# A change to a kernel

A Trainium2 kernel in Tile for eight cores. Each change is traced through the code before it is run; then its result is given, and at the end why.

## The inputs

From the reference program:

~~~python
kernel_name = 'mk_adj_resnorm_d4_adj_r2_e7fe7d'
~~~

The reference program's inputs, by name, type and shape, before any split over the cores:

~~~text
x: bfloat16 [2048, 256]
adj: bfloat16 [2048, 2048]
L0_gnn_W_sa: bfloat16 [256, 256]
L0_gnn_a_sa: bfloat16 [1, 512]
L0_gnn_W_gcnb: bfloat16 [256, 256]
L0_gnn_b_gcnb: bfloat16 [256]
L0_gnn_Wa: bfloat16 [1, 512]
L0_gnn_ba: bfloat16 [1]
L0_gnn_Wb: bfloat16 [1, 512]
L0_gnn_bb: bfloat16 [1]
L1_gnn_W: bfloat16 [8, 256, 32]
L1_gnn_b: bfloat16 [8, 32]
L2_gnn_W: bfloat16 [256, 256]
L2_gnn_b: bfloat16 [256]
L3_gnn_W: bfloat16 [256, 256]
L3_gnn_b: bfloat16 [256]
~~~

## The kernel

This version passes the check below.

~~~python
from concourse import bass, mybir
from concourse.masks import make_identity
BF = mybir.dt.bfloat16
F32 = mybir.dt.float32
ALU = mybir.AluOpType
ACT = mybir.ActivationFunctionType
ENG = mybir.EngineType
C8 = ("core_a", "core_b", "hbm")
EPS = 1e-5
CC = 0.01 / 0.99
def input_shard_spec():
    return {"x": (C8, None), "adj": (C8, None)}
def kernel(tc, ins, outs):
    nc = tc.nc
    ins = {k: v[:] for k, v in ins.items()}
    out = outs[0]
    groups = [list(range(8))]
    with tc.sbuf_pool(name="sb", bufs=1) as sb, tc.psum_pool(name="ps", bufs=1) as ps:
        def S(shape, dt, name, **kw):
            return sb.tile(shape, dt, name=name, **kw)
        xg0 = [S([128, 8, 256], BF, f"xg0_{t}") for t in range(2)]
        srg = S([128, 8, 4], F32, "srg")
        xg = [[S([128, 8, 256], BF, f"xg_{l}_{t}") for t in range(2)] for l in range(4)]
        sg = [[S([128, 8, 1], F32, f"sg_{l}_{t}") for t in range(2)] for l in range(3)]
        shared = [a[:] for p in sg for a in p] + [a[:] for a in xg0] + [srg[:]] + [a[:] for p in xg for a in p]
        ones = S([128, 128], BF, "ones")
        nc.vector.memset(ones[:], 1.0)
        nc.scalar.preload_act_table_set("exp_and_others")
        epst = S([128, 1], F32, "epst")
        nc.vector.memset(epst[:], EPS)
        dge = S([128, 1], F32, "dge")
        nc.vector.memset(dge[:], 1e-8)
        mhalf = S([128, 1], F32, "mhalf")
        nc.vector.memset(mhalf[:], -0.5)
        x_own = S([128, 2, 256], BF, "x_own")
        nc.sync.dma_start(out=x_own[:], in_=ins["x"].rearrange("(t p) d -> p t d", p=128))
        wsa = S([128, 2, 256], BF, "wsa")
        nc.sync.dma_start(out=wsa[:], in_=ins["L0_gnn_W_sa"].rearrange("(h p) e -> p h e", p=128))
        a_row = S([1, 512], BF, "a_row")
        nc.scalar.dma_start(out=a_row[:], in_=ins["L0_gnn_a_sa"])
        wrow = S([8, 128], BF, "wrow")
        adjn = [S([128, 2, 512], BF, f"adjn{g}") for g in range(4)]
        adj_v = ins["adj"].rearrange("(t p) m -> p t m", p=128)
        def adj_ld(eng, g):
            eng.dma_start(out=adjn[g][:], in_=adj_v[:, :, g * 512 : (g + 1) * 512])
        adj_ld(nc.sync, 0)
        adj_ld(nc.sync, 1)
        adj_ld(nc.sync, 2)
        bab = S([128, 2], BF, "bab")
        babf = S([128, 2], F32, "babf")
        wg = S([128, 2, 258], BF, "wg")
        bg = S([128, 256], BF, "bg")
        w1 = S([128, 2, 256], BF, "w1")
        w2n = S([128, 2, 256], BF, "w2n")
        w3n = S([128, 2, 256], BF, "w3n")
        b1 = S([128, 256], BF, "b1")
        b2 = S([128, 256], BF, "b2")
        b3 = S([128, 256], BF, "b3")
        ident = S([128, 128], BF, "ident")
        make_identity(nc, ident[:])
        EN = {ENG.PE, ENG.DVE, ENG.Activation, ENG.Pool, ENG.SP}
        with tc.collective(replica_groups=groups, shared_outs=shared, sems=17) as cc, tc.manual_schedule(engines=EN):
            sems = list(cc.sems)
            def bcast(i, dst, src, pat):
                inc = cc.remote_dma_broadcast_einops(dst, src, remote_sem=sems[i], repeat=pat)
                cc.wait_inc(sems[i], inc, acquire=[dst])
            dmy = ps.tile([128, 512], F32, name="dmy", tag="dmy", bufs=1)
            def warm(n, dst=dmy):
                for _ in range(n):
                    nc.tensor.matmul(dst[:], lhsT=ones[:, 0:128], rhs=ones[:, 0:1].to_broadcast([128, 512]), start=True, stop=True, skip_group_check=True)
            def PT(shape, dt, name, tag, bufs):
                return ps.tile(shape, dt, name=name, tag=tag, bufs=bufs)
            aT = S([128, 16, 256], BF, "aT")
            tps = []
            def adj_t(g):
                tp = PT([128, 4, 256], BF, "tp", "tp", 2)
                tps.append(tp)
                for j in range(4):
                    for t in range(2):
                        nc.tensor.transpose(tp[:, j, t * 128 : (t + 1) * 128], adjn[g][:, t, j * 128 : (j + 1) * 128], ident[:])
            def adj_c(eng, g):
                (nc.scalar.copy if eng else nc.vector.tensor_copy)(aT[:, g * 4 : g * 4 + 4, :], tps[g][:])
            warm(5)
            a_ps = PT([128, 512], F32, "a_ps", "y", 2)
            nc.tensor.matmul(a_ps[:], lhsT=ones[0:1, 0:128], rhs=a_row[:], start=True, stop=True)
            xT_ps = PT([128, 2, 256], BF, "xT_ps", "acc1", 1)
            for t in range(2):
                for h in range(2):
                    nc.tensor.transpose(xT_ps[:, h, t * 128 : (t + 1) * 128], x_own[:, t, h * 128 : (h + 1) * 128], ident[:])
            xT = S([128, 2, 256], BF, "xT")
            nc.scalar.copy(xT[:], xT_ps[:])
            bcast(1, xg0[0][:], x_own[:, 0, :], "R p d -> S p R d")
            vf = S([128, 2, 2], F32, "vf")
            junk = S([128, 256], F32, "junk")
            vc = S([128, 2, 1], BF, "vc")
            vl = S([128, 2, 128], BF, "vl")
            def vec(s):
                for h in range(2):
                    nc.vector.scalar_tensor_tensor(
                        out=junk[:], in0=wsa[:, h, :], scalar=1.0, in1=a_ps[:, (1 - s) * 256 : (2 - s) * 256],
                        op0=ALU.mult, op1=ALU.mult, accum_out=vf[:, h, s : s + 1],
                    )
            vec(0)
            nc.vector.tensor_copy(vc[:], vf[:, :, 0:1])
            warm(1)
            adj_t(0)
            sr_ps = PT([128, 2], F32, "sr_ps", "y", 2)
            k = 0
            for t in range(2):
                for h in range(2):
                    nc.tensor.matmul(sr_ps[:, t : t + 1], lhsT=xT[:, h, t * 128 : (t + 1) * 128], rhs=vc[:, h, :], start=(k == 0), stop=(k == 3), skip_group_check=True)
                    k += 1
            sr = S([128, 2, 2], F32, "sr")
            nc.scalar.activation(sr[:, 1, :], sr_ps[:], ACT.Exp, scale=-0.01)
            nc.scalar.activation(sr[:, 0, :], sr_ps[:], ACT.Copy, scale=-1.0)
            adj_ld(nc.scalar, 3)
            bcast(0, srg[:], sr[:].rearrange("p a t -> p (a t)"), "R p f -> S p R f")
            bcast(2, xg0[1][:], x_own[:, 1, :], "R p d -> S p R d")
            nc.gpsimd.memset(wrow[0:1, 0:1], 0.0)
            nc.sync.dma_start(out=wrow[0:4, :], in_=ins["L0_gnn_Wa"].rearrange("o (k p) -> (o k) p", p=128))
            nc.sync.dma_start(out=wrow[4:8, :], in_=ins["L0_gnn_Wb"].rearrange("o (k p) -> (o k) p", p=128))
            nc.sync.dma_start(out=wg[:, :, 0:256], in_=ins["L0_gnn_W_gcnb"].rearrange("(h p) e -> p h e", p=128))
            nc.sync.dma_start(out=bg[:], in_=ins["L0_gnn_b_gcnb"].partition_broadcast(128))
            nc.sync.dma_start(out=bab[:, 0:1], in_=ins["L0_gnn_ba"].partition_broadcast(128))
            nc.sync.dma_start(out=bab[:, 1:2], in_=ins["L0_gnn_bb"].partition_broadcast(128))
            for h in range(2):
                nc.sync.dma_start(out=w1[:, h].rearrange("p (h e) -> p h e", h=8), in_=ins["L1_gnn_W"].rearrange("h (k p) e -> k p h e", p=128)[h])
            nc.sync.dma_start(out=b1[:], in_=ins["L1_gnn_b"].rearrange("h e -> (h e)").partition_broadcast(128))
            nc.sync.dma_start(out=w2n[:], in_=ins["L2_gnn_W"].rearrange("(h p) e -> p h e", p=128))
            nc.sync.dma_start(out=w3n[:], in_=ins["L3_gnn_W"].rearrange("(h p) e -> p h e", p=128))
            nc.sync.dma_start(out=b2[:], in_=ins["L2_gnn_b"].partition_broadcast(128))
            nc.sync.dma_start(out=b3[:], in_=ins["L3_gnn_b"].partition_broadcast(128))
            vec(1)
            adj_c(0, 0)
            for h in range(2):
                nc.vector.tensor_scalar(vl[:, h, :], ones[:, 0:128], vf[:, h, 1:2], None, op0=ALU.mult)
            adj_t(1)
            adj_c(1, 1)
            sl_ps = PT([128, 256], F32, "sl_ps", "sl", 1)
            for h in range(2):
                nc.tensor.matmul(sl_ps[:], lhsT=vl[:, h, :], rhs=xT[:, h, :], start=(h == 0), stop=(h == 1))
            accA = [PT([128, 264], F32, f"accA{t}", f"acc{t}", 1) for t in range(2)]
            lhs0 = lambda kk: xg0[kk // 8][:, kk % 8, :]
            def mm(acc, lhs, rhsT, t, ks, first, last):
                for i, (kk, c) in enumerate(ks):
                    for h in range(2):
                        nc.tensor.matmul(
                            acc[:, h * 128 : (h + 1) * 128], lhsT=lhs(kk)[:, h * 128 : (h + 1) * 128], rhs=rhsT[:, c, t * 128 : (t + 1) * 128],
                            start=(first and i == 0 and h == 0), stop=(last and i == len(ks) - 1 and h == 1), skip_group_check=True,
                        )
            KS = [[(t2 * 8 + r, r * 2 + t2) for r in range(8)] for t2 in range(2)]
            for t in range(2):
                mm(accA[t], lhs0, aT, t, KS[0][:2], True, False)
            for t in range(2):
                mm(accA[t], lhs0, aT, t, KS[0][2:4], False, False)
            adj_t(2)
            for t in range(2):
                mm(accA[t], lhs0, aT, t, KS[1][:4], False, False)
            dg_ps = PT([128, 4], F32, "dg_ps", "dmy", 1)
            def degrees(a, b):
                for kk in range(a, b):
                    for t in range(2):
                        nc.tensor.matmul(
                            dg_ps[:, t : t + 1], lhsT=aT[:, kk, t * 128 : (t + 1) * 128], rhs=ones[:, 0:1],
                            start=(t == 0 and kk == 0), stop=False, skip_group_check=True,
                        )
            degrees(0, 8)
            adj_t(3)
            wr_ps = PT([128, 8], BF, "wr_ps", "y", 2)
            nc.tensor.transpose(wr_ps[:], wrow[:], ident[0:8, 0:8])
            vx = S([128, 2, 3], BF, "vx")
            tab = S([128, 2, 2], F32, "tab")
            epn = S([128, 2], F32, "epn")
            eT = S([128, 16, 256], BF, "eT")
            qm = S([128, 16, 256], BF, "qm")
            ex = S([128, 16, 256], BF, "ex")
            def e_exp(g):
                for kk in range(g * 4, g * 4 + 4):
                    nc.scalar.activation(ex[:, kk, :], sl_ps[:], ACT.Exp, scale=-0.99, bias=srg[:, kk // 2, kk % 2 : kk % 2 + 1])
            def e_qm(g):
                for kk in range(g * 4, g * 4 + 4):
                    nc.vector.tensor_scalar(qm[:, kk, :], aT[:, kk, :], 0.0, srg[:, kk // 2, 2 + kk % 2 : 3 + kk % 2], op0=ALU.not_equal, op1=ALU.mult)
            def e_min(g):
                a, b = g * 4, g * 4 + 4
                nc.vector.tensor_tensor(eT[:, a:b, :], ex[:, a:b, :], qm[:, a:b, :], op=ALU.min)
            for g in range(4):
                e_exp(g)
            e_qm(0)
            adj_c(0, 2)
            e_qm(1)
            e_qm(2)
            adj_c(0, 3)
            wrs = S([128, 8], BF, "wrs")
            nc.vector.tensor_copy(wrs[:], wr_ps[:])
            wv = wrs[:].rearrange("p (w k) -> p k w", w=2)
            for h in range(2):
                nc.gpsimd.tensor_copy(vx[:, h, 0:2], wv[:, 2 + h])
                nc.gpsimd.tensor_copy(wg[:, h, 256:258], wv[:, h])
            nc.gpsimd.tensor_copy(vx[:, :, 2:3], vf[:, :, 1:2])
            nc.gpsimd.tensor_copy(babf[:], bab[:])
            e_min(1)
            e_min(0)
            for t in range(2):
                mm(accA[t], lhs0, aT, t, KS[0][4:6] + KS[1][4:6], False, False)
            for t in range(2):
                mm(accA[t], lhs0, aT, t, KS[0][6:] + KS[1][6:], False, True)
            def evac(eng, acc, name):
                s = S([128, 256], BF, name, tag="accs", bufs=4)
                if eng == 0:
                    nc.vector.tensor_copy(s[:], acc[:, 0:256])
                else:
                    nc.scalar.copy(s[:], acc[:, 0:256])
                return s
            KN = [(t2 * 8 + r, r * 2 + t2) for r in range(8) for t2 in range(2)]
            sm_ps = PT([128, 2, 3], F32, "sm_ps", "y", 2)
            k = 0
            for t in range(2):
                for h in range(2):
                    nc.tensor.matmul(sm_ps[:, t, :], lhsT=xT[:, h, t * 128 : (t + 1) * 128], rhs=vx[:, h, :], start=(k == 0), stop=(k == 3), skip_group_check=True)
                    k += 1
            sA = [evac(t, accA[t], f"sA{t}") for t in range(2)]
            e_qm(3)
            nc.vector.tensor_tensor(tab[:], sm_ps[:, :, 0:2], babf[:].unsqueeze(1).to_broadcast([128, 2, 2]), op=ALU.add)
            nc.scalar.activation(epn[:], sm_ps[:, :, 2], ACT.Exp, scale=0.01)
            e_min(2)
            e_min(3)
            dgm = S([128, 4], F32, "dgm")
            deg = dgm[:, 0:2]
            bst = S([128, 6], F32, "bst")
            bmv = S([128, 2], F32, "bmv")
            epd = S([128, 2], F32, "epd")
            nc.gpsimd.tensor_scalar(epn[:], epn[:], EPS, None, op0=ALU.mult)
            tb = S([128, 2, 256], F32, "tb")
            att = S([128, 2, 2], F32, "att")
            cst = S([128, 2, 2], F32, "cst")
            rc0 = S([128, 2], F32, "rc0")
            yb = [None, None]
            def post_a(t):
                yb[t] = PT([128, 258], F32, f"yb{t}", "y", 2)
                for h in range(2):
                    nc.tensor.matmul(yb[t][:], lhsT=sA[t][:, h * 128 : (h + 1) * 128], rhs=wg[:, h, :], start=(h == 0), stop=False, skip_group_check=True)
                nc.tensor.matmul(yb[t][:, 0:256], lhsT=ident[:], rhs=bg[:], start=False, stop=True, skip_group_check=True)
            def gate():
                for t in range(2):
                    nc.vector.tensor_tensor(cst[:, t, :], yb[t][:, 256:258], tab[:, t, :], op=ALU.add)
                w_mean(0, 0, 0)
                nc.scalar.activation(att[:], cst[:], ACT.Tanh, scale=0.5)
                nc.vector.tensor_scalar(cst[:], att[:], 0.5, 0.5, op0=ALU.mult, op1=ALU.add)
                nc.vector.reciprocal(rc0[:], cst[:, :, 0])
            def tbs(t):
                nc.scalar.activation(tb[:, t, :], yb[t][:, 0:256], ACT.Copy, scale=cst[:, t, 1:2])
            wn = [w2n, w3n]
            wnc = [S([128, 2, 256], BF, f"wnc{i}") for i in range(2)]
            wst = S([128, 4, 6], F32, "wst")
            wmv = S([128, 4, 2], F32, "wmv")
            def w_mean(step, i, h):
                j = 2 * i + h
                if step == 0:
                    nc.vector.bn_stats(wst[:, j, :], wn[i][:, h, :])
                elif step == 1:
                    nc.vector.bn_aggr(wmv[:, j, :], wst[:, j, :])
                else:
                    (nc.vector if i else nc.gpsimd).tensor_scalar(wnc[i][:, h, :], wn[i][:, h, :], wmv[:, j, 0:1], None, op0=ALU.subtract)
            accE = [PT([128, 264], F32, f"accE{t}", f"acc{t}", 1) for t in range(2)]
            mm(accE[0], lhs0, eT, 0, KN[:8], True, False)
            post_a(0)
            post_a(1)
            gate()
            tbs(0)
            w_mean(0, 0, 1)
            w_mean(0, 1, 0)
            mm(accE[0], lhs0, eT, 0, KN[8:], False, True)
            sE = [None, None]
            sE[0] = evac(1, accE[0], "sE0")
            tbs(1)
            dn_ps = PT([128, 2], F32, "dn_ps", "tp", 2)
            ca = S([128, 2], F32, "ca")
            def den(t):
                for kk, c in KN:
                    nc.tensor.matmul(dn_ps[:, t : t + 1], lhsT=eT[:, c, t * 128 : (t + 1) * 128], rhs=ones[:, 0:1], start=(t == 0 and c == 0), stop=(t == 1 and c == 15), skip_group_check=True)
                nc.vector.tensor_scalar(ca[:, t : t + 1], dn_ps[:, t : t + 1], epn[:, t : t + 1], rc0[:, t : t + 1], op0=ALU.add, op1=ALU.mult)
                if t == 0:
                    w_mean(1, 0, 0)
                    w_mean(1, 0, 1)
                nc.vector.reciprocal(ca[:, t : t + 1], ca[:, t : t + 1])
            den(0)
            w_mean(2, 0, 0)
            mm(accE[1], lhs0, eT, 1, KN[:2], True, False)
            ya = [None, None]
            z = [S([128, 256], F32, f"z{t}") for t in range(2)]
            th = [S([128, 256], F32, f"th{t}") for t in range(2)]
            u0 = [S([128, 256], BF, f"u0_{t}") for t in range(2)]
            def send(l, t, u):
                bcast(3 + 2 * l + t, xg[l][t][:], u[:], "R p d -> S p R d")
            def send_s(l, t, sc):
                bcast(11 + 2 * l + t, sg[l][t][:], sc[:], "R p f -> S p R f")
            onesd = S([128, 128], BF, "onesd")
            nc.gpsimd.memset(onesd[:], -1.0 / 256)
            w1c = S([128, 2, 256], BF, "w1c")
            wT = [S([128, 2, 256], BF, f"wT{i}") for i in range(2)]
            wp = PT([128, 2, 2, 256], BF, "wp", "sl", 1)
            def w_t(i):
                for oh in range(2):
                    for ih in range(2):
                        nc.tensor.transpose(wp[:, i, ih, oh * 128 : (oh + 1) * 128], wnc[i][:, oh, ih * 128 : (ih + 1) * 128], ident[:])
            dst_wc = []
            def center(src, dst, tag, bufs):
                wc = PT([128, 2, 256], F32, "wc", tag, bufs)
                dst_wc.append((dst, wc))
                for h in range(2):
                    nc.tensor.matmul(wc[:, h, :], lhsT=ident[:], rhs=src(h), start=(h == 0), stop=False, skip_group_check=True)
                    for h2 in range(2):
                        nc.tensor.matmul(wc[:, h, :], lhsT=onesd[:], rhs=src(h2), start=False, stop=(h == 1 and h2 == 1), skip_group_check=True)
            lnd = S([128, 2], F32, "lnd")
            lpd = S([128, 2], F32, "lpd")
            sqd = S([128, 2], F32, "sqd")
            def post_e(t):
                ya[t] = PT([128, 256], F32, f"ya{t}", "y", 2)
                for h in range(2):
                    nc.tensor.matmul(ya[t][:], lhsT=sE[t][:, h * 128 : (h + 1) * 128], rhs=wsa[:, h, :], start=(h == 0), stop=(h == 1))
                nc.vector.scalar_tensor_tensor(out=z[t][:], in0=ya[t][:], scalar=ca[:, t : t + 1], in1=tb[:, t, :], op0=ALU.mult, op1=ALU.add)
                nc.scalar.activation(th[t][:], z[t][:], ACT.Tanh, scale=0.5)
            def ln0(t):
                nc.vector.scalar_tensor_tensor(out=u0[t][:], in0=th[t][:], scalar=0.5, in1=x_own[:, t, :], op0=ALU.mult, op1=ALU.add)
                send(0, t, u0[t])
            mv = [[S([128, 2], F32, f"mv{l}_{t}") for t in range(2)] for l in range(4)]
            rs = [[S([128, 1], F32, f"rs{l}_{t}") for t in range(2)] for l in range(4)]
            aS = [S([128, 8, 256], BF, f"aS{t}") for t in range(2)]
            def sc_pool(l, t, r, n):
                hs = slice(n * 128, (n + 1) * 128)
                nc.gpsimd.tensor_scalar(aS[t][:, r, hs], aT[:, 2 * r + t, hs], sg[l - 1][t][:, r, :], None, op0=ALU.mult)
            def sc1(l, t, r):
                if l != 2 and (t, r) == (1, 6):
                    for n in range(2 if l == 3 else 1):
                        sc_pool(l, t, r, n)
                elif r % 4 == 3:
                    nc.scalar.activation(aS[t][:, r, :], aT[:, 2 * r + t, :], ACT.Copy, scale=sg[l - 1][t][:, r, :])
                else:
                    nc.vector.tensor_scalar(aS[t][:, r, :], aT[:, 2 * r + t, :], sg[l - 1][t][:, r, :], None, op0=ALU.mult)
            def scale_a(l, t, ra, rb):
                for r in range(ra, rb):
                    sc1(l, t, r)
            def stats(l, t, src):
                st = S([128, 6], F32, f"st{l}_{t}")
                nc.vector.bn_stats(st[:], src)
                if l in (0, 2) and t == 1:
                    sc1(l + 1, 0, 1 - l // 2)
                nc.vector.bn_aggr(mv[l][t][:], st[:])
            def rstd0(t):
                vv = S([128, 1], F32, f"vv{t}")
                if t == 0:
                    nc.vector.tensor_scalar(vv[:], mv[0][t][:, 1:2], EPS, None, op0=ALU.add)
                    nc.gpsimd.tensor_tensor(rs[0][t][:], vv[:], mhalf[:], op=ALU.pow)
                else:
                    nc.scalar.activation(vv[:], mv[0][t][:, 1:2], ACT.Ln, bias=epst[:])
                    nc.scalar.activation(rs[0][t][:], vv[:], ACT.Exp, scale=-0.5)
                send_s(0, t, rs[0][t])
            post_e(0)
            w_mean(0, 1, 1)
            w_mean(1, 1, 0)
            w_mean(1, 1, 1)
            mm(accE[1], lhs0, eT, 1, KN[2:], False, True)
            ln0(0)
            sE[1] = evac(1, accE[1], "sE1")
            stats(0, 0, u0[0][:])
            den(1)
            rstd0(0)
            w_mean(2, 0, 1)
            post_e(1)
            w_mean(2, 1, 0)
            w_mean(2, 1, 1)
            ln0(1)
            sc1(1, 0, 0)
            nc.scalar.preload_act_table_set("natural_log_exp_and_others")
            stats(0, 1, u0[1][:])
            rstd0(1)
            center(lambda h: w1[:, h, :], w1c, "tp", 2)
            degrees(8, 16)
            for ih in range(2):
                for oh in range(2):
                    nc.tensor.matmul(
                        dg_ps[:, 2 + ih : 3 + ih], lhsT=wnc[1][:, oh, ih * 128 : (ih + 1) * 128], rhs=onesd[:, 0:1],
                        start=False, stop=(ih == 1 and oh == 1), skip_group_check=True,
                    )
            w_t(1)
            bb = [[b1, b1], [S([128, 256], F32, f"bb2_{t}") for t in range(2)], [S([128, 256], F32, f"bb3_{t}") for t in range(2)]]
            def neg_mean(eng, t):
                eng.tensor_scalar(nmr[t][:], mv[2][t][:, 0:1], rsl[t][:], -1.0, op0=ALU.mult, op1=ALU.mult)
            nmr = [S([128, 1], F32, f"nmr{t}") for t in range(2)]
            def resid(l, t, u, sc, split=False):
                tmp = S([128, 256], F32, f"tmp{l}_{t}")
                if l == 3:
                    nc.scalar.activation(tmp[:], u, ACT.Identity, scale=sc[:], bias=nmr[t][:])
                else:
                    nc.vector.tensor_scalar(tmp[:], u, mv[l - 1][t][:, 0:1], sc[:], op0=ALU.subtract, op1=ALU.mult)
                return tmp if split else resid_b(l, t, tmp)
            def resid_b(l, t, tmp):
                rr = S([128, 256], BF, f"r{l}_{t}")
                nc.gpsimd.tensor_tensor(rr[:], tmp[:], bb[l - 1][t][:], op=ALU.add)
                return rr
            uu, rsl = u0, rs[0]
            for l in range(1, 4):
                cur = xg[l - 1]
                yprev = y if l > 1 else None
                acc = [PT([128, 264], F32, f"acc{l}_{t}", f"acc{t}", 1) for t in range(2)]
                y = [PT([128, 256], F32, f"yy{l}_{t}", "y", 2) for t in range(2)] if l < 3 else [a[:, 0:256] for a in acc]
                def mml(n, t, rs_, first, last):
                    for i, r in enumerate(rs_):
                        if l == 3:
                            nc.tensor.matmul(
                                y[n], lhsT=aS[t][:, r, n * 128 : (n + 1) * 128], rhs=cur[t][:, r, :],
                                start=(first and i == 0), stop=(last and i == len(rs_) - 1), skip_group_check=True,
                            )
                            continue
                        for h in range(2):
                            nc.tensor.matmul(
                                acc[n][:, h * 128 : (h + 1) * 128], lhsT=cur[t][:, r, h * 128 : (h + 1) * 128], rhs=aS[t][:, r, n * 128 : (n + 1) * 128],
                                start=(first and i == 0 and h == 0), stop=(last and i == len(rs_) - 1 and h == 1), skip_group_check=True,
                            )
                RO = [0, 1, 2, 4, 5, 6, 3, 7]
                rr = [None, None]
                scale_a(l, 0, (2, 0, 1)[l - 1], 8)
                src = [v[:] for v in uu] if l < 3 else [v[:] for v in yprev]
                if l < 3:
                    rr[0] = resid(l, 0, src[0], rsl[0], split=(l == 1))
                else:
                    rr[0] = rr3
                    neg_mean(nc.vector, 1)
                if l == 1:
                    w_t(0)
                    nc.vector.tensor_copy(wT[0][:], wp[:, 0])
                scale_a(l, 1, 0, 8)
                if l == 1:
                    rr[0] = resid_b(l, 0, rr[0])
                    sc_pool(l, 1, 6, 1)
                    nc.scalar.copy(w1c[:], dst_wc[0][1][:])
                if l != 2:
                    rr[1] = resid(l, 1, src[1], rsl[1])
                if l == 1:
                    nc.vector.tensor_copy(dgm[:], dg_ps[:])
                    nc.vector.tensor_scalar(epd[:], deg[:], 1e-8, EPS, op0=ALU.add, op1=ALU.mult)
                    for h in range(2):
                        nc.vector.tensor_scalar(wT[1][:, h, :], wp[:, 1, h], dgm[:, 2 + h : 3 + h], None, op0=ALU.add)
                    nc.gpsimd.tensor_scalar(bb[1][0][:], b2[:], deg[:, 0:1], None, op0=ALU.mult)
                def ident_r(t):
                    nc.tensor.matmul(y[t][:], lhsT=ident[:], rhs=rr[t][:], start=(l < 3), stop=False, skip_group_check=True)
                if l < 3:
                    for i, r in enumerate(RO):
                        for n in range(2):
                            mml(n, 0, [r], i == 0, False)
                else:
                    for i, r in enumerate(RO):
                        for n in range(2 if i < 5 else 1):
                            mml(n, 0, [r], i == 0, False)
                        if r == 3:
                            ident_r(0)
                def wmm(t, s):
                    if t == 0:
                        ident_r(t)
                    for h in range(2):
                        rhs = w1c[:, h, :] if l == 1 else wT[l - 2][:, h, :]
                        nc.tensor.matmul(y[t][:], lhsT=s[:, h * 128 : (h + 1) * 128], rhs=rhs, start=False, stop=(h == 1), skip_group_check=True)
                def rT_in(t):
                    for h in range(2):
                        nc.tensor.transpose(rT_ps[t][:, h], rr[t][:, h * 128 : (h + 1) * 128], ident[:])
                    (nc.scalar.copy if t else nc.vector.tensor_copy)(rT[t][:], rT_ps[t])
                def v_r(t):
                    for h in range(2):
                        nc.tensor.matmul(vp[t][:], lhsT=rT[t][:, h, :], rhs=wT[1][:, h, :], start=(h == 0), stop=False, skip_group_check=True)
                def v_s(t, s):
                    for h in range(2):
                        nc.tensor.matmul(vp[t][:], lhsT=s[:, h * 128 : (h + 1) * 128], rhs=w23[:, h, :], start=False, stop=(h == 1), skip_group_check=True)
                if l == 2:
                    rT_all = PT([128, 2, 2, 128], BF, "rT_all", "sl", 1)
                    rT_ps = [rT_all[:, t] for t in range(2)]
                    rT = [S([128, 2, 128], BF, f"rT{t}") for t in range(2)]
                    vp = [PT([128, 256], F32, f"vp{t}", "tp", 2) for t in range(2)]
                    rT_in(0)
                    rr[1] = resid(l, 1, src[1], rsl[1])
                    nc.vector.bn_stats(bst[:], b3[:])
                    nc.vector.bn_aggr(bmv[:], bst[:])
                    for t in range(2):
                        nc.gpsimd.tensor_scalar(bb[2][t][:], b3[:], bmv[:, 0:1], sqd[:, t : t + 1], op0=ALU.subtract, op1=ALU.mult)
                lv = [S([128, 1], F32, f"lv{l}_{t}") for t in range(2)]
                un = [S([128, 256], BF, f"u{l}_{t}") for t in range(2)]
                rq = [S([128, 1], F32, f"rq{t}") for t in range(2)] if l == 2 else rs[l]
                def ev(t):
                    nc.scalar.copy(un[t][:], y[t][:] if l == 1 else vp[t][:])
                    send(l, t, un[t])
                def rstd(t):
                    nc.scalar.activation(lv[t][:], mv[l][t][:, 1:2], ACT.Ln, bias=epst[:] if l < 3 else epd[:, t : t + 1])
                    nc.scalar.activation(rs[l][t][:], lv[t][:], ACT.Exp, scale=-0.5, bias=lnd[:, t : t + 1] if l == 2 else 0.0)
                    if l < 3:
                        send_s(l, t, rs[l][t])
                def rstd_q(t):
                    nc.scalar.activation(rq[t][:], lv[t][:], ACT.Exp, scale=-0.5, bias=lpd[:, t : t + 1])
                def fin(t):
                    nc.vector.tensor_scalar(un[t][:], y[t][:], rs[l][t][:], None, op0=ALU.mult)
                    send(l, t, un[t])
                if l == 3:
                    R1 = [0, 1, 3, 2, 6, 4, 7, 5]
                    mml(0, 1, R1, False, True)
                    mml(1, 0, RO[5:], False, False)
                    mml(1, 1, R1[:6], False, False)
                    ident_r(1)
                    mml(1, 1, R1[6:], False, True)
                else:
                    R1 = [0, 1, 3, 2, 4, 7, 5, 6] if l == 1 else RO
                    mml(0, 1, R1, False, True)
                if l < 3:
                    s0 = evac(1, acc[0], f"s{l}_0")
                if l == 2:
                    v_r(0)
                if l < 3:
                    mml(1, 1, R1[: 3 if l == 2 else 4], False, False)
                    if l == 2:
                        v_s(0, s0)
                    wmm(0, s0)
                    if l == 2:
                        ev(0)
                        rT_in(1)
                        mml(1, 1, R1[3:4], False, False)
                    mml(1, 1, R1[4:7], False, False)
                    mml(1, 1, R1[7:], False, True)
                    if l == 2:
                        v_r(1)
                    ident_r(1)
                if l < 3:
                    if l == 1:
                        ev(0)
                    if l == 1:
                        nc.scalar.activation(lnd[:], deg[:], ACT.Ln, bias=dge[:])
                        s1 = evac(1, acc[1], f"s{l}_1")
                        nc.gpsimd.tensor_scalar(bb[1][1][:], b2[:], deg[:, 1:2], None, op0=ALU.mult)
                    stats(l, 0, un[0][:] if l == 1 else y[0][:])
                    if l == 2:
                        rstd(0)
                        rstd_q(0)
                        rsl = rq
                        neg_mean(nc.gpsimd, 0)
                        s1 = evac(0, acc[1], f"s{l}_1")
                    if l == 2:
                        v_s(1, s1)
                    wmm(1, s1)
                    if l == 1:
                        rstd(0)
                    ev(1)
                    if l == 2:
                        rr3 = resid(3, 0, y[0][:], rq[0])
                    if l == 1:
                        w23 = S([128, 2, 256], BF, "w23")
                        gp = PT([128, 2, 256], F32, "gp", "tp", 2)
                        for ih in range(2):
                            for oh in range(2):
                                nc.tensor.matmul(
                                    gp[:, ih, :], lhsT=wnc[0][:, oh, ih * 128 : (ih + 1) * 128], rhs=wT[1][:, oh, :],
                                    start=(ih == 0 and oh == 0), stop=(ih == 1 and oh == 1), skip_group_check=True,
                                )
                        nc.scalar.copy(w23[:], gp[:])
                        nc.scalar.activation(sqd[:], lnd[:], ACT.Exp, scale=0.5)
                    stats(l, 1, un[1][:] if l == 1 else y[1][:])
                    rstd(1)
                    if l == 2:
                        rstd_q(1)
                    if l == 1:
                        nc.gpsimd.tensor_scalar(lpd[:], lnd[:], 0.5, None, op0=ALU.mult)
                        nc.gpsimd.tensor_scalar(lnd[:], lnd[:], -0.5, None, op0=ALU.mult)
                    warm(3 - l, PT([128, 512], F32, "dmy2", "dmy", 1))
                else:
                    for t in range(2):
                        nc.scalar.activation(junk[:], y[t][:], ACT.Square, scale=1.0 / 16, accum_out=mv[l][t][:, 1:2])
                        rstd(t)
                        fin(t)
                uu, rsl = un, rq
        ov = out.rearrange("(r t p) d -> t p r d", t=2, p=128)
        for t in range(2):
            nc.sync.dma_start(out=ov[t], in_=xg[3][t][:])
~~~

## The check

Each version is built for the chip and then run in the instruction-level simulator with its race detector on. The run must end, and the outputs must be finite and agree with the reference within bounds. A version can fail by a data race, a semaphore race, a deadlock, NaN or inf, wrong values, a read of memory that it has not written, or a refusal by the build. The simulator fills memory that was never written with NaN and refuses most reads of bytes that still belong to an earlier tile. Tile gives a tile its slot at its first write; tiles of one tag take their slots in the order in which the code first writes them, while other ready work may be reordered; a deadlock over slots is found when the kernel is built.

## Change 1, to the kernel above

~~~diff
--- before.py
+++ after.py
@@ -28,6 +28,10 @@
         nc.scalar.preload_act_table_set("exp_and_others")
         epst = S([128, 1], F32, "epst")
         nc.vector.memset(epst[:], EPS)
+        eps4 = S([128, 1], F32, "eps4")
+        nc.vector.memset(eps4[:], 4 * EPS)
+        four = S([128, 1], BF, "four")
+        nc.vector.memset(four[:], 4.0)
         dge = S([128, 1], F32, "dge")
         nc.vector.memset(dge[:], 1e-8)
         mhalf = S([128, 1], F32, "mhalf")
@@ -164,10 +168,6 @@
                             dg_ps[:, t : t + 1], lhsT=aT[:, kk, t * 128 : (t + 1) * 128], rhs=ones[:, 0:1],
                             start=(t == 0 and kk == 0), stop=False, skip_group_check=True,
                         )
-            degrees(0, 8)
-            adj_t(3)
-            wr_ps = PT([128, 8], BF, "wr_ps", "y", 2)
-            nc.tensor.transpose(wr_ps[:], wrow[:], ident[0:8, 0:8])
             vx = S([128, 2, 3], BF, "vx")
             tab = S([128, 2, 2], F32, "tab")
             epn = S([128, 2], F32, "epn")
@@ -186,9 +186,17 @@
             for g in range(4):
                 e_exp(g)
             e_qm(0)
+            e_qm(1)
             adj_c(0, 2)
-            e_qm(1)
+            mm(accA[0], lhs0, aT, 0, KS[0][4:6] + KS[1][4:6], False, False)
+            adj_t(3)
+            wr_ps = PT([128, 8], BF, "wr_ps", "y", 2)
+            nc.tensor.transpose(wr_ps[:], wrow[:], ident[0:8, 0:8])
+            mm(accA[1], lhs0, aT, 1, KS[0][4:6] + KS[1][4:6], False, False)
+            accE = [PT([128, 264], F32, f"accE{t}", "tp", 2) for t in range(2)]
+            KN = [(t2 * 8 + r, r * 2 + t2) for r in range(8) for t2 in range(2)]
             e_qm(2)
+            e_min(0)
             adj_c(0, 3)
             wrs = S([128, 8], BF, "wrs")
             nc.vector.tensor_copy(wrs[:], wr_ps[:])
@@ -198,10 +206,12 @@
                 nc.gpsimd.tensor_copy(wg[:, h, 256:258], wv[:, h])
             nc.gpsimd.tensor_copy(vx[:, :, 2:3], vf[:, :, 1:2])
             nc.gpsimd.tensor_copy(babf[:], bab[:])
+            x2 = S([128, 2, 256], BF, "x2")
+            for t in range(2):
+                nc.gpsimd.tensor_scalar(x2[:, t, :], x_own[:, t, :], 2.0, None, op0=ALU.mult)
+            e_qm(3)
             e_min(1)
-            e_min(0)
-            for t in range(2):
-                mm(accA[t], lhs0, aT, t, KS[0][4:6] + KS[1][4:6], False, False)
+            mm(accE[0], lhs0, eT, 0, KN[:4], True, False)
             for t in range(2):
                 mm(accA[t], lhs0, aT, t, KS[0][6:] + KS[1][6:], False, True)
             def evac(eng, acc, name):
@@ -211,7 +221,6 @@
                 else:
                     nc.scalar.copy(s[:], acc[:, 0:256])
                 return s
-            KN = [(t2 * 8 + r, r * 2 + t2) for r in range(8) for t2 in range(2)]
             sm_ps = PT([128, 2, 3], F32, "sm_ps", "y", 2)
             k = 0
             for t in range(2):
@@ -219,7 +228,6 @@
                     nc.tensor.matmul(sm_ps[:, t, :], lhsT=xT[:, h, t * 128 : (t + 1) * 128], rhs=vx[:, h, :], start=(k == 0), stop=(k == 3), skip_group_check=True)
                     k += 1
             sA = [evac(t, accA[t], f"sA{t}") for t in range(2)]
-            e_qm(3)
             nc.vector.tensor_tensor(tab[:], sm_ps[:, :, 0:2], babf[:].unsqueeze(1).to_broadcast([128, 2, 2]), op=ALU.add)
             nc.scalar.activation(epn[:], sm_ps[:, :, 2], ACT.Exp, scale=0.01)
             e_min(2)
@@ -229,8 +237,8 @@
             bst = S([128, 6], F32, "bst")
             bmv = S([128, 2], F32, "bmv")
             epd = S([128, 2], F32, "epd")
-            nc.gpsimd.tensor_scalar(epn[:], epn[:], EPS, None, op0=ALU.mult)
-            tb = S([128, 2, 256], F32, "tb")
+            nc.gpsimd.tensor_scalar(epn[:], epn[:], 4 * EPS, None, op0=ALU.mult)
+            tb = S([128, 2, 256], BF, "tb")
             att = S([128, 2, 2], F32, "att")
             cst = S([128, 2, 2], F32, "cst")
             rc0 = S([128, 2], F32, "rc0")
@@ -243,12 +251,26 @@
             def gate():
                 for t in range(2):
                     nc.vector.tensor_tensor(cst[:, t, :], yb[t][:, 256:258], tab[:, t, :], op=ALU.add)
-                w_mean(0, 0, 0)
+                w_mean(0, 0, 1)
                 nc.scalar.activation(att[:], cst[:], ACT.Tanh, scale=0.5)
-                nc.vector.tensor_scalar(cst[:], att[:], 0.5, 0.5, op0=ALU.mult, op1=ALU.add)
+                nc.vector.tensor_scalar(cst[:], att[:], 1.0, 1e-9, op0=ALU.add, op1=ALU.max)
                 nc.vector.reciprocal(rc0[:], cst[:, :, 0])
+            dn_ps = PT([128, 2], F32, "dn_ps", "sl", 1)
+            dinv = S([128, 2], F32, "dinv")
+            ca = S([128, 2], F32, "ca")
+            sc = S([128, 2], F32, "sc")
+            def den(t, a, b):
+                for kk, c in KN[a:b]:
+                    nc.tensor.matmul(dn_ps[:, t : t + 1], lhsT=eT[:, c, t * 128 : (t + 1) * 128], rhs=four[:], start=(t == 0 and c == 0), stop=(t == 1 and c == 15), skip_group_check=True)
+            def gate_den(t):
+                nc.vector.tensor_scalar(dinv[:, t : t + 1], dn_ps[:, t : t + 1], epn[:, t : t + 1], rc0[:, t : t + 1], op0=ALU.add, op1=ALU.mult)
+                nc.vector.tensor_scalar(sc[:, t : t + 1], dinv[:, t : t + 1], cst[:, t, 1:2], 0.25, op0=ALU.mult, op1=ALU.mult)
+                nc.vector.reciprocal(ca[:, t : t + 1], dinv[:, t : t + 1])
             def tbs(t):
-                nc.scalar.activation(tb[:, t, :], yb[t][:, 0:256], ACT.Copy, scale=cst[:, t, 1:2])
+                if t == 0:
+                    nc.vector.tensor_scalar(tb[:, t, :], yb[t][:, 0:256], sc[:, t : t + 1], None, op0=ALU.mult)
+                else:
+                    nc.scalar.activation(tb[:, t, :], yb[t][:, 0:256], ACT.Copy, scale=sc[:, t : t + 1])
             wn = [w2n, w3n]
             wnc = [S([128, 2, 256], BF, f"wnc{i}") for i in range(2)]
             wst = S([128, 4, 6], F32, "wst")
@@ -261,34 +283,30 @@
                     nc.vector.bn_aggr(wmv[:, j, :], wst[:, j, :])
                 else:
                     (nc.vector if i else nc.gpsimd).tensor_scalar(wnc[i][:, h, :], wn[i][:, h, :], wmv[:, j, 0:1], None, op0=ALU.subtract)
-            accE = [PT([128, 264], F32, f"accE{t}", f"acc{t}", 1) for t in range(2)]
-            mm(accE[0], lhs0, eT, 0, KN[:8], True, False)
+            mm(accE[0], lhs0, eT, 0, KN[4:8], False, False)
+            for t in range(2):
+                den(t, 0, 8)
             post_a(0)
             post_a(1)
+            w_mean(0, 0, 0)
             gate()
+            mm(accE[0], lhs0, eT, 0, KN[8:12], False, False)
+            den(0, 8, 16)
+            mm(accE[0], lhs0, eT, 0, KN[12:], False, True)
+            den(1, 8, 16)
+            sE = [None, None]
+            gate_den(0)
             tbs(0)
-            w_mean(0, 0, 1)
+            sE[0] = evac(1, accE[0], "sE0")
+            gate_den(1)
+            tbs(1)
             w_mean(0, 1, 0)
-            mm(accE[0], lhs0, eT, 0, KN[8:], False, True)
-            sE = [None, None]
-            sE[0] = evac(1, accE[0], "sE0")
-            tbs(1)
-            dn_ps = PT([128, 2], F32, "dn_ps", "tp", 2)
-            ca = S([128, 2], F32, "ca")
-            def den(t):
-                for kk, c in KN:
-                    nc.tensor.matmul(dn_ps[:, t : t + 1], lhsT=eT[:, c, t * 128 : (t + 1) * 128], rhs=ones[:, 0:1], start=(t == 0 and c == 0), stop=(t == 1 and c == 15), skip_group_check=True)
-                nc.vector.tensor_scalar(ca[:, t : t + 1], dn_ps[:, t : t + 1], epn[:, t : t + 1], rc0[:, t : t + 1], op0=ALU.add, op1=ALU.mult)
-                if t == 0:
-                    w_mean(1, 0, 0)
-                    w_mean(1, 0, 1)
-                nc.vector.reciprocal(ca[:, t : t + 1], ca[:, t : t + 1])
-            den(0)
+            w_mean(1, 0, 0)
+            w_mean(1, 0, 1)
             w_mean(2, 0, 0)
-            mm(accE[1], lhs0, eT, 1, KN[:2], True, False)
+            mm(accE[1], lhs0, eT, 1, KN[:5], True, False)
             ya = [None, None]
-            z = [S([128, 256], F32, f"z{t}") for t in range(2)]
-            th = [S([128, 256], F32, f"th{t}") for t in range(2)]
+            th = [S([128, 256], BF, f"th{t}") for t in range(2)]
             u0 = [S([128, 256], BF, f"u0_{t}") for t in range(2)]
             def send(l, t, u):
                 bcast(3 + 2 * l + t, xg[l][t][:], u[:], "R p d -> S p R d")
@@ -315,13 +333,13 @@
             lpd = S([128, 2], F32, "lpd")
             sqd = S([128, 2], F32, "sqd")
             def post_e(t):
-                ya[t] = PT([128, 256], F32, f"ya{t}", "y", 2)
-                for h in range(2):
-                    nc.tensor.matmul(ya[t][:], lhsT=sE[t][:, h * 128 : (h + 1) * 128], rhs=wsa[:, h, :], start=(h == 0), stop=(h == 1))
-                nc.vector.scalar_tensor_tensor(out=z[t][:], in0=ya[t][:], scalar=ca[:, t : t + 1], in1=tb[:, t, :], op0=ALU.mult, op1=ALU.add)
-                nc.scalar.activation(th[t][:], z[t][:], ACT.Tanh, scale=0.5)
+                ya[t] = PT([128, 256], F32, f"ya{t}", f"acc{t}", 1)
+                for h in range(2):
+                    nc.tensor.matmul(ya[t][:], lhsT=sE[t][:, h * 128 : (h + 1) * 128], rhs=wsa[:, h, :], start=(h == 0), stop=False, skip_group_check=True)
+                nc.tensor.matmul(ya[t][:], lhsT=ident[:], rhs=tb[:, t, :], start=False, stop=True, skip_group_check=True)
+                nc.scalar.activation(th[t][:], ya[t][:], ACT.Tanh, scale=ca[:, t : t + 1])
             def ln0(t):
-                nc.vector.scalar_tensor_tensor(out=u0[t][:], in0=th[t][:], scalar=0.5, in1=x_own[:, t, :], op0=ALU.mult, op1=ALU.add)
+                nc.vector.tensor_tensor(u0[t][:], th[t][:], x2[:, t, :], op=ALU.add)
                 send(0, t, u0[t])
             mv = [[S([128, 2], F32, f"mv{l}_{t}") for t in range(2)] for l in range(4)]
             rs = [[S([128, 1], F32, f"rs{l}_{t}") for t in range(2)] for l in range(4)]
@@ -349,21 +367,21 @@
             def rstd0(t):
                 vv = S([128, 1], F32, f"vv{t}")
                 if t == 0:
-                    nc.vector.tensor_scalar(vv[:], mv[0][t][:, 1:2], EPS, None, op0=ALU.add)
+                    nc.vector.tensor_scalar(vv[:], mv[0][t][:, 1:2], 4 * EPS, None, op0=ALU.add)
                     nc.gpsimd.tensor_tensor(rs[0][t][:], vv[:], mhalf[:], op=ALU.pow)
                 else:
-                    nc.scalar.activation(vv[:], mv[0][t][:, 1:2], ACT.Ln, bias=epst[:])
+                    nc.scalar.activation(vv[:], mv[0][t][:, 1:2], ACT.Ln, bias=eps4[:])
                     nc.scalar.activation(rs[0][t][:], vv[:], ACT.Exp, scale=-0.5)
                 send_s(0, t, rs[0][t])
             post_e(0)
             w_mean(0, 1, 1)
             w_mean(1, 1, 0)
             w_mean(1, 1, 1)
-            mm(accE[1], lhs0, eT, 1, KN[2:], False, True)
+            mm(accE[1], lhs0, eT, 1, KN[5:], False, True)
             ln0(0)
             sE[1] = evac(1, accE[1], "sE1")
             stats(0, 0, u0[0][:])
-            den(1)
+            degrees(0, 8)
             rstd0(0)
             w_mean(2, 0, 1)
             post_e(1)
~~~

### Trace

1. Diff by hunk.
 - `eps4` (4e-5, F32) and `four` (4.0, BF): two [128,1] tiles, memset on VectorE.
 - `degrees(0, 8)`, `adj_t(3)` and the `wr_ps` transpose leave their place after `adj_t(2)`.
 - `e_qm(1)` goes ahead of `adj_c(0, 2)`. The third accA chunk is split around `adj_t(3)`/`wr_ps`. `accE` changes from tags `acc0`/`acc1` to `tp`. `KN` and `e_min(0)` move up.
 - New `x2` (Pool); `e_qm(3)` moves up; accE[0] starts with `KN[:4]`.
 - `epn` is scaled by 4·EPS; `tb` becomes BF.
 - The gate becomes att+1 with a floor of 1e-9; `dn_ps` moves to tag `sl`; new `dinv`, `sc`, `gate_den`; `tbs` changes.
 - accE/den work is reordered; `z` is removed and `th` becomes BF.
 - `post_e` writes `ya` in tag `acc{t}` and adds `tb` by an identity matmul; `ln0` adds `x2`.
 - `rstd0` uses 4·EPS; `KN[2:]` becomes `KN[5:]`; `degrees(0, 8)` replaces `den(1)`.

2. New constants. `four` and `eps4` are memset before the collective section and read under those names in `den` and `rstd0`. `four[:]` is a BF SBUF moving operand of one column, legal beside BF eT.

3. Tag `tp`, two slots. First writes in code order: tp0, tp1, tp2, tp3, accE0, accE1, wc, gp, vp0, vp1. Does the moved `adj_t(3)` still come before accE? Its transposes stand before `mm(accE[0], lhs0, eT, 0, KN[:4], True, False)`, so yes. tp2 waits for `adj_c(0, 0)`, tp3 for `adj_c(1, 1)`, accE0 for `adj_c(0, 2)`, accE1 for `adj_c(0, 3)`. wc waits for accE0's reader `sE[0] = evac(1, accE[0], "sE0")`, and gp for accE1's reader sE1. Each releaser is written earlier. accE takes 264·4 = 1056 bytes of a 2048-byte bank.

4. Could PE and VectorE lock each other here? PE order: adj_t(2), accA chunks, accA[0] on c = 8, 10, 9, 11, adj_t(3), wr_ps, accA[1], accE[0] on c = 0..3. VectorE order: e_qm(0), e_qm(1), adj_c(2), e_qm(2), e_min(0), adj_c(3), wrs, e_qm(3), e_min(1).
 - accA[0] waits for adj_c(2), which needs only adj_t(2), ahead of it on PE.
 - e_qm(1) reads aT 4..7 from ScalarE's `adj_c(1, 1)`, which precedes the e_exp calls on ScalarE.
 - adj_c(3) waits for adj_t(3), which waits for nothing VectorE does after adj_c(2).
 - accE[0] waits for e_min(0), which needs ScalarE's `e_exp(0)` and e_qm(0).
 The graph has no cycle.

5. eT readers. KN begins (0,0), (8,1), (1,2), (9,3). `KN[:4]` reads eT 0..3, written by e_min(0) above it. `KN[4:8]` and `den(t, 0, 8)` read up to 7, covered by e_min(1). Later chunks read 8..15 after e_min(2) and e_min(3), whose qm 12..15 come from the moved `e_qm(3)`, itself after adj_c(3). Every read has an earlier writer.

6. accE accumulation. accE[0] chunks are [:4], [4:8], [8:12], [12:], with `first` only on the first and `last` only on the last; accE[1] has [:5] and [5:]. All 16 blocks are taken once. The start at h=0 clears the bank's bits, so h=1's first write overwrites its other columns. The Trainium skill's PSUM page states that `first_mm` clears bits over the bank and a matmul on a clear bit overwrites.

7. `dn_ps`. den(0,0,8) starts at c=0 and clears the bank. den(1,0,8) opens column 1 without a start, so it overwrites a clear bit. Then t=0, c=8..15 and t=1, c=8..15 accumulate, with stop at (1,15). The start condition is true once. `gate_den(0)` reads after the last matmul is written, so the reads depend on both columns' group. Tag `sl` runs sl_ps, dn_ps, wp, rT_all: sl_ps ends with e_exp(3), dn_ps with gate_den(1), and wp's first write `w_t(1)` is later.

8. Tag `acc`. acc0: accA0, ya0, acc1_0; acc1: xT_ps, accA1, ya1, acc1_1. ya0 waits for sA0, ya1 for sA1, and the layer accumulators for the Tanh reads. Tag `y`: a_ps, sr_ps, wr_ps, sm_ps, yb0, yb1, then layer 1's `y`. yb0 waits for wrs; yb1 waits for the tab and epn reads; layer 1 waits for tbs. Banks stay 1+2+1+1+2+1 = 8.

9. Tag `dmy`. With `degrees(0, 8)` moved, is dg_ps's start still first? Its call stands after `sE[1]` and before `degrees(8, 16)`; kk=0, t=0 alone starts. Columns 2 and 3 follow without a start. dgm reads later, and all of aT is ready.

10. New arithmetic. cst = 2σ, so rc0 = 1/(2σa). dn = 4·den, epn = 4·EPS·exp, hence dinv = 2(den+ε)/σa. ca = half the old ca. sc = dinv·2σb·0.25 = σb/(old ca). Then tanh(ca·(ya + sc·yb)) equals tanh(0.5·(old ca·ya + σb·yb)), the old value. u0 = th + 2x is twice the old u0; variance is four times, EPS is 4·EPS in both arms of `rstd0`, so rs is half. xg·sg and `(u - mean)·rs` are unchanged.

11. Precision. Could BF `tb` break the bounds? It rounds one addend relatively; ca then scales it back, and u0 was already BF. The error is like that of other BF stages. The floor `1e-9` keeps rc0 finite, and dinv stays positive because epn is positive.

12. Legality and writers. The x2 op is Pool on SBUF only. `sc` uses one F32 pointer scalar and one immediate; dinv uses two F32 pointers, and the VectorE page asks two pointer scalars to share a dtype. dn_ps and yb are each the single PSUM input. The ident/tb operands are both BF. ya's group starts at h=0 and stops at the identity matmul. x2 is written from x_own before `ln0`. No remaining line reads `z`.

13. Neighbours. w_mean stages: (0,0,0), (0,0,1), then (0,1,0), (1,0,0), (1,0,1), (2,0,0), later (0,1,1), (1,1,·): each mean after its stats. `sE` is defined before use, and gate, den and w_mean are called only after their definitions. Broadcast sends and semaphore indices keep their order. ScalarE still uses Tanh, Exp and Copy before the second table preload. `accs` keeps sA0, sA1, sE0, sE1.

14. Weighing. No ordering fault, slot cycle or unwritten read emerged. The riskiest new access is accE[0]'s first write into the slot of tp2; it closes with `adj_c(0, 2)`, ahead on VectorE and dependent only on earlier PE work. The remaining doubt is BF rounding of `tb` and `th`. The forecast is a pass.

Verdict before the run: it passes the check (chance of passing: 88 in 100).

### Result

The version passed the check.

## Why change 1 passed

A near version read memory that it had not written, or went out of bounds:

~~~text
concourse.bass_interp.WorkerFailure: Worker process crashed during simulation: 1 (exit code 1), 2 (exit code 1), 5 (exit code 1), 6 (exit code 1), 7 (exit code 1), 8 (exit code 1)
Worker 1 raised RuntimeError: Attempt to read data for sbuf tensor aT_165 (id: 48) accessed memory that's uninitialized
(The other workers' errors are in this exception's `raised`, and on stderr.)
~~~

From that version to this one:

~~~diff
--- before.py
+++ after.py
@@ -169,11 +169,4 @@
                             start=(t == 0 and kk == 0), stop=False, skip_group_check=True,
                         )
-            mm(accA[0], lhs0, aT, 0, KS[0][4:6] + KS[1][4:6], False, False)
-            adj_t(3)
-            wr_ps = PT([128, 8], BF, "wr_ps", "y", 2)
-            nc.tensor.transpose(wr_ps[:], wrow[:], ident[0:8, 0:8])
-            mm(accA[1], lhs0, aT, 1, KS[0][4:6] + KS[1][4:6], False, False)
-            accE = [PT([128, 264], F32, f"accE{t}", "tp", 2) for t in range(2)]
-            KN = [(t2 * 8 + r, r * 2 + t2) for r in range(8) for t2 in range(2)]
             vx = S([128, 2, 3], BF, "vx")
             tab = S([128, 2, 2], F32, "tab")
@@ -196,4 +189,11 @@
             e_qm(1)
             adj_c(0, 2)
+            mm(accA[0], lhs0, aT, 0, KS[0][4:6] + KS[1][4:6], False, False)
+            adj_t(3)
+            wr_ps = PT([128, 8], BF, "wr_ps", "y", 2)
+            nc.tensor.transpose(wr_ps[:], wrow[:], ident[0:8, 0:8])
+            mm(accA[1], lhs0, aT, 1, KS[0][4:6] + KS[1][4:6], False, False)
+            accE = [PT([128, 264], F32, f"accE{t}", "tp", 2) for t in range(2)]
+            KN = [(t2 * 8 + r, r * 2 + t2) for r in range(8) for t2 in range(2)]
             e_qm(2)
             e_min(0)
~~~

The place most easily broken is the moved matmul `mm(accA[0], lhs0, aT, 0, KS[0][4:6] + KS[1][4:6], False, False)`. `KS[t2]` entry r carries the aT block r·2+t2, so these four entries read aT blocks 8, 10, 9 and 11. Their only writer is `adj_c(0, 2)`, which fills `aT[:, 8:12, :]` from `tps[2]`. In the passing version that copy stands directly above the matmul, so a read-after-write dependency exists and TensorE waits for VectorE.

The near version differs only in placing the same block before the `vx` allocation, thus ahead of `adj_c(0, 2)` in the code. Tile tracks dependencies by access history, so a read traced before the write has no writer to wait for. The later copy can only be ordered after the read. The message names `aT_165` as uninitialized SBUF; likely the first such read is accA[0] on blocks 8 to 11, though the message names no instruction.

The rule, a read must be traced after its writer, comes from the code and Tile's dependency tracking; the message confirms it. The other moved readers hold too: `degrees(0, 8)` comes after all four copies, and accE[0]'s `KN[:4]` reads eT 0 to 3 after `e_min(0)`.

On a chip. No chip run of this version is shown, and a pass in the simulator leaves that open.

The trace in hindsight. The forecast was right. Step 4 decided it, with "accA[0] waits for adj_c(2), which needs only adj_t(2), ahead of it on PE"; step 5 did the same for eT. Step 14 named accE[0]'s slot as the riskiest access; the near run points instead to the aT read of accA[0], which step 4 had closed.

Step 7 holds in "the reads depend on both columns' group": the operand of `gate_den(0)` is `dn_ps[:, t : t + 1]`, column 0 only, but both columns share a bank, where Tile orders two engines, and `gate_den(0)` stands after `den(1, 8, 16)`.

Step 1 is false in "The third accA chunk is split": `KS[0][4:6] + KS[1][4:6]` is the fourth chunk, after `KS[0][:2]`, `KS[0][2:4]` and `KS[1][:4]`. Nothing later in the trace rests on that count.

The pass settles step 14's doubt about BF `tb` and `th` within the check's bounds.

To carry over. When matmuls are moved among the copies that fill their operand, expand the index list (here KS entries to aT blocks) and check that the copy writing each block is traced above the read.
